# A change to a kernel

A Trainium2 kernel in raw Bass. Each change is traced through the code before it is run; then its result is given, and at the end why.

## The inputs

From the reference program:

~~~python
kernel_name = 'mk_gnn_resnorm_d2_gnn_r8_2a0757'
~~~

The reference program's inputs, by name, type and shape:

~~~text
x: float32 [12500, 128]
src: int32 [200000]
dst: int32 [200000]
edge_attr_128: float32 [200000, 128]
L0_gnn_W_l: float32 [128, 128]
L0_gnn_W_r: float32 [128, 128]
L0_gnn_att: float32 [4, 32]
L0_gnn_bias: float32 [128]
L0_gnn_ln_gamma: float32 [128]
L0_gnn_ln_beta: float32 [128]
L1_gnn_W1: float32 [128, 128]
L1_gnn_b1: float32 [128]
L1_gnn_W2: float32 [128, 128]
L1_gnn_b2: float32 [128]
~~~

## The kernel

This version passes the check below. Parts that the changes do not touch are left out, as marked.

~~~python
from contextlib import ExitStack
import concourse.bass as bass
from concourse import mybir
F32 = mybir.dt.float32
I32 = mybir.dt.int32
ALU = mybir.AluOpType
ACT = mybir.ActivationFunctionType
AX = mybir.AxisListType
P = 128
D = 128
H = 4
C = D // H
T = 8
G = P * T
U = 4
UP = 10
R = 5
HC = C + 1
WC = H * HC + H
NA = 48
DW = D + H
PITCH = 144
BIG = 2.0 ** 112
GAT_SLOPE, MLP_SLOPE, EPS = 0.2, 0.01, 1e-5
SOFT_LINKS = 5
EXTRA = 0
LAST = 2
REAL = 12500
SPAN = 2 * P
LAG = 1
BACK = 3
AHEAD = 1
class Group:
    def __init__(self, j, c, u=U):
        self.j, self.c, self.u = j, c, u
    def __add__(self, n):
        return Group(self.j, self.c + n, self.u)
    def times(self, a, b=0):
        return a * self.c + b if self.j is None else self.j * (self.u * a) + (a * self.c + b)
    def use(self, a, b, ring=U):
        at = a * (self.c // ring) + b
        return at if self.j is None else self.j * (a * (self.u // ring)) + at
    def at_least(self, n):
        return self.j is not None or self.c >= n
# ... lines 45 to 54 left out
def sweep(eng, groups, step, ends=None, layer=0, back=1):
# ... lines 56 to 67 left out
def walk(eng, tag, groups, step, back, extra=0, wants=()):
# ... lines 69 to 95 left out
def wait_alone(eng, waits, sem, value):
    eng.wait_ge(sem, value)
    eng.sem_inc(waits, 1)
class Chain:
    def __init__(self, eng, sem):
        self.eng, self.sem, self.base, self.n = eng, sem, 0, 0
    def at(self, base, n=0):
        self.base, self.n = base, n
    def mark(self, ins):
        self.n += 1
        ins.then_inc(self.sem, 1)
    def link(self, ins):
        self.mark(ins)
        self.eng.wait_ge(self.sem, self.base + self.n)
def build(nc, a, out, edges, groups, blocks):
# ... lines 111 to 116 left out
    with ctx:
# ... lines 118 to 123 left out
        sums_table = nc.dram_tensor("sums_table", (nodes + P, WC), F32, kind="Internal").ap()
        e_table = nc.dram_tensor("e_table", (nodes, H), F32, kind="Internal").ap()
        x1_table = nc.dram_tensor("x1_table", (nodes, D), F32, kind="Internal").ap()
        rows = [sb(f"rows{s}", [P, T, PITCH]) for s in range(U)]
        ident = sb("ident", [P, P])
# ... lines 129 to 138 left out
        bias, gamma, beta, b2 = (sb(n, [P, D]) for n in ("bias", "gamma", "beta", "b2"))
# ... lines 140 to 150 left out
        spots = groups // U + LAST
        homes = sb("homes", [1, spots + 2], I32)
# ... lines 153 to 167 left out
        logits, fwd, run = (sb(n, [P, H * T]) for n in ("logits", "fwd", "run"))
# ... lines 169 to 194 left out
        pool_waits, pe_waits, v_waits, sp_waits, act_waits = (
            nc.alloc_semaphore(n) for n in ("pool_waits", "pe_waits", "v_waits", "sp_waits", "act_waits"))
        sems = {}
        def S(name):
            if name not in sems:
                sems[name] = nc.alloc_semaphore(name)
            return sems[name]
        def end_phase(*kept):
            ending = [n for n in sems if n not in kept]
            nc.clear_and_free_semaphores([sems[n] for n in ending])
            nc.all_engine_barrier()
            for n in ending:
                del sems[n]
# ... lines 208 to 228 left out
        def heads_of(t):
            return t.rearrange("p b (h c) -> p b h c", h=H)
        def two(t):
            return t[:, :].unsqueeze(1).to_broadcast([P, 2, D])
# ... lines 233 to 237 left out
                def load(q):
                    if q.at_least(2 * R):
                        sp.wait_ge(S("x_taken"), q.times(1, 1 - 2 * R))
                    s = q.c % (2 * R)
                    sp.dma_start(ring_x[s], x_pair[q.times(1)]).then_inc(S(f"x_in{s}"), 16)
# ... lines 243 to 340 left out
                def link(ins):
                    nonlocal done
                    done += 1
                    ins.then_inc(S("node_chain"), 1)
                    v.wait_ge(S("node_chain"), done)
# ... lines 346 to 416 left out
        SET = 1864
        room = sums[:, :, :].rearrange("p b k -> p (b k)")
        msets = room[:, 3 * groups * T:3 * groups * T + (1 + LAST) * SET].rearrange("p (f w) -> p f w", w=SET)
        at_x, at_xl, at_sums, at_pair, at_tmp, at_stat = 0, 256, 520, 792, 808, 816
        at_agg, at_self, at_norm, at_out = 840, 1096, 1352, 1608
        def piece(k, at, width=2 * D):
            return msets[:, k, at:at + width]
        def in_two(t):
            return t.rearrange("p (b d) -> p b d", b=2)
        def sums_of(k0, k1):
            return msets[:, k0:k1, at_sums:at_sums + 2 * WC].rearrange("p f (b k) -> p f b k", b=2)
        def pair_of_weights(k0, k1):
            return msets[:, k0:k1, at_pair:at_pair + 4 * H].rearrange("p f (k b) -> p f k b", k=2)
        flat_h = [t[:, :, :].rearrange("p t d -> p (t d)") for t in ph]
        sum_bank = [flat_h[1][:, 0:2 * D], flat_h[1][:, 0:2 * D], flat_h[0][:, 0:2 * D], pT1[:, 0:2 * D]]
        out_of_bank = [flat_h[1][:, 512:512 + 2 * D], flat_h[1][:, 512:512 + 2 * D], flat_h[0][:, 512:512 + 2 * D], pT2[:, 0:2 * D]]
        def at_rows(table, eng, start, width):
            at = eng.snap(start, min_val=0, max_val=nodes - SPAN)
            return bass.AP(table.tensor, at * width, [[2 * width, P], [1, 2 * width]])
        def load_rows(eng, start, k, landed):
            for at, table, width in ((at_x, a["x"], D), (at_xl, xl_table, DW), (at_pair + 2 * H, e_table, H)):
                eng.dma_start(piece(k, at, 2 * width), at_rows(table, eng, start, width)).then_inc(S(landed), 16)
        def stats_at(k0, k1):
            return msets[:, k0:k1, at_stat:at_stat + 24].rearrange("p f (b s) -> p f b s", b=2)
        def merge_phase(g):
# ... lines 442 to 460 stand in the diff
            sp.dma_start(dst_near[s][:, :], bass.AP(a["dst"].tensor, g.times(G), [[T, P], [1, T + 2]]))\
              .then_inc(S(f"near_in0{s}"), 16)
# ... lines 463 to 469 left out
        with nc.Block() as block:
            @block.sync
            def _(sp):
                base, n, n_more, home = (sp.alloc_register(r) for r in ("sp_base", "sp_n", "sp_n_more", "sp_home"))
# ... lines 474 to 477 left out
                def step(g, near):
                    if g.j is None and g.c >= groups:
                        return
                    if merge_phase(g) == 3:
                        m = merge_of(g)
                        sp.load([home], homes[0:1, bass.ds(m.times(1), 1)])
                        wait_alone(sp, sp_waits, S("e_out"), 16)
                        wait_alone(sp, sp_waits, S("m_residual"), m.times(1, 1))
# ... lines 486 to 488 left out
                    span = near(g)
                    sp.dma_start(xr_win[s][:, :], window(span[0])).then_inc(S(f"xr_in{s}"), 16)
                    sp.reg_mov(base, span[0])
                    def further():
                        sp.reg_add(base, base, P)
                        sp.reg_add(n_more, n_more, 1)
                        wait_alone(sp, sp_waits, S("xr_more_used"), sp.snap(n_more, min_val=1, max_val=1 << 20))
                        sp.dma_start(xr_more[:, :], window(base)).then_inc(S("xr_more_in"), 16)
                    further_windows(sp, n, span, further)
# ... lines 498 to 504 stand in the diff
                for s in range(BACK):
                    sp.wait_ge(S(f"rows_free0{s}"), groups // U + 1)
                    sp.dma_start(src_idx[s][:, :], bass.AP(a["src"].tensor, s * G, [[T, P], [1, T]]))\
                      .then_inc(S(f"src_in1{s}"), 16)
            @block.gpsimd
            def _(pool):
                with pool.Fori(0, groups // U) as j:
                    for s in range(U):
                        wait_alone(pool, pool_waits, S(f"src_in0{s}"), j * 16 + 16)
                        wait_alone(pool, pool_waits, S(f"rows_free0{s}"), j + 1)
                        for t in range(T):
                            pool.indirect_dma_start(rows[s][:, t, 0:DW], None, xl_table[:, :],
                                                    bass.IndirectOffsetOnAxis(ap=src_idx[s][:, t:t + 1], axis=0))\
                                .then_inc(S(f"gathered0{s}"), 16)
            @block.tensor
            def _(pe):
# ... lines 521 to 524 left out
                count = lambda r: pe.snap(r, min_val=1, max_val=1 << 20)
                pe.sem_inc(S("xr_more_used"), 1)
                pe.sem_inc(S("node_more_used"), 1)
                pe.sem_inc(S("edge_more_used"), 1)
                pe.sem_inc(S("m_residual"), 1)
# ... lines 530 to 556 left out
                def attend(g):
# ... lines 558 to 560 left out
                    for t in range(T):
                        if t % 4 == 0:
                            pe.wait_ge(S("relu_ready"), g.times(2, 1 + t // 4))
                        ins = pe.matmul(out_t[:, t, :], relu_h[0][:, t, :], att_heads[:, :], start=(t == 0), stop=(t == T - 1))
# ... lines 565 to 569 left out
                def sum_up(g, span):
                    w = wmsg[g.c % 2]
                    def visit(k):
                        pe.reg_add(n_win, n_win, 1)
                        for t in range(T):
                            ins = pe.matmul(pA[k][:, 0:WC], edge_of[k][:, t, :], w[:, t, :],
                                            start=(t == 0), stop=(t == T - 1))
                        return ins
                    def further():
                        pe.reg_add(n_sum, n_sum, 1)
                        wait_alone(pe, pe_waits, S("edge_more_made"), count(n_sum))
                        visit(1).then_inc(S("edge_more_used"), 1)
                        wait_alone(pe, pe_waits, S("edge_more_used"), count(n_sum) + 1)
                        pe.sem_inc(S("summed"), 1)
                        wait_alone(pe, pe_waits, S("win_ready"), count(n_win))
                    further_windows(pe, n, span, further)
                    pe.wait_ge(S("edge_of_made"), g.times(1, 1))
                    ins = visit(0)
                    if not (g.j is None and g.c + 2 >= groups):
                        ins = turn_pens(g + 2)
                    ins.then_inc(S("summed"), 1)
                def pick_last(g):
# ... lines 592 to 612 stand in the diff
                def step(g, near):
                    more = not (g.j is None and g.c >= groups)
                    beyond = not (g.j is None and g.c + 1 >= groups)
# ... lines 616 to 622 left out
                    if more:
# ... lines 624 to 626 left out
                        pe.transpose(pT1[0:H, P:2 * P], run_h[:, :, 0], ident[:, :]).then_inc(S("ends_across"), 1)
                    if beyond:
                        targets(g + 1, near(g + 1))
                    if more:
                        wait_alone(pe, pe_waits, S("carry_ready"), g.times(1, 1))
# ... lines 632 to 642 left out
                    if g.at_least(1):
                        pick_last(g + -1)
# ... lines 645 to 660 stand in the diff
                act.reg_mov(n_win, 0)
                act.reg_mov(n_out, 0)
                count = lambda r: act.snap(r, min_val=1, max_val=1 << 20)
                home = act.alloc_register("act_home")
                act.sem_inc(S("x1_out"), 16)
# ... lines 666 to 704 stand in the diff
                   .then_inc(S("win_out"), 16)
                def relu(g):
                    for half, k in enumerate(range(0, T, 4)):
# ... lines 708 to 714 left out
                def keep(g, span, between):
                    def visit(k):
                        act.reg_add(n_win, n_win, 1)
                        act.reg_add(n_out, n_out, 16)
                        act.wait_ge(S("summed"), count(n_win))
                        act.wait_ge(S("win_out"), count(n_out))
                        act.activation(win[:, :], pA[k][:, 0:WC], ACT.Copy).then_inc(S("win_ready"), 1)
                        if k == 0 and not (g.j is None and g.c + 2 >= groups):
                            take_pens()
                        if merge_phase(g + 1) == 1:
                            wait_alone(act, act_waits, S("m_sums_in"), merge_of(g + 1).times(16, 16))
                        act.wait_ge(S("win_ready"), count(n_win))
                        at = act.snap(node, min_val=0, max_val=nodes - 1)
# ... lines 728 to 754 left out
                def node_one_hot(g):
                    of = node_of[g.c % 2][:, :]
                    act.wait_ge(S("distance_made"), g.times(1, 1))
                    act.activation(of, of, ACT.Relu, scale=-1.0, bias=one[:, :]).then_inc(S("node_of_made"), 1)
                def step(g, near):
# ... lines 760 to 776 left out
                    def exp_now():
                        if not (g.j is None and g.c >= groups):
                            exponentials(g)
# ... lines 780 to 788 stand in the diff
                        exp_now()
                        act.wait_ge(S("first_turned"), 2)
# ... lines 791 to 794 left out
                    if merge_phase(g) == 4:
# ... lines 796 to 835 stand in the diff
                    "v_n", "v_n_hide", "v_n_hide_link", "v_n_sum", "v_n_sum_link"))
                for r in (n_hide, n_hide_link, n_sum, n_sum_link):
                    v.reg_mov(r, 0)
                count = lambda r: v.snap(r, min_val=1, max_val=1 << 20)
                for s in range(U):
                    v.sem_inc(S(f"rows_free0{s}"), 1)
                v.sem_inc(S("dst_taken0"), U)
                v.sem_inc(S("src_taken0"), U)
# ... lines 844 to 851 left out
                def further_one_hots(g, span):
                    s = g.c % U
                    first, ids = first_node[:, s:s + 1], dst_row[s][:, 1:1 + G].rearrange("n (p t) -> n p t", t=T)
                    def further():
                        v.reg_add(n_hide, n_hide, 1)
                        wait_alone(v, v_waits, S("node_of_made"), g.times(1, 1))
# ... lines 858 to 909 left out
                def edge_one_hot(g, span):
# ... lines 911 to 914 left out
                    one_hot = lambda k: v.tensor_tensor(edge_of[k][:, :, :], dst_rel[:, :].unsqueeze(2).to_broadcast([P, T, P]),
                                                        near_row.unsqueeze(1).to_broadcast([P, T, P]), ALU.is_equal)
                    def further():
# ... lines 918 to 920 left out
                        wait_alone(v, v_waits, S("edge_more_made"), count(n_sum))
                        v.tensor_scalar(dst_rel[:, :], dst_rel[:, :], -float(P), None, ALU.add)\
                         .then_inc(S("rel_chain"), 1)
                        wait_alone(v, v_waits, S("rel_chain"), count(n_sum))
                    further_windows(v, n, span, further)
                    one_hot(0).then_inc(S("edge_of_made"), 1)
                def shift(g):
# ... lines 928 to 935 left out
                    v.tensor_tensor(w[:, :, H * HC:WC], top[:, :, :].rearrange("p h t -> p t h"),
                                    is_last[g.c % 2][:, :].unsqueeze(2).to_broadcast([P, T, H]), ALU.mult)
                    v.tensor_tensor(shifted[:, :, T], from_f[:, :, 0], top[:, :, 0], ALU.subtract)
                    v.tensor_tensor(shifted[:, :, 0:T], by_head(logit), top[:, :, :], ALU.subtract)\
                     .then_inc(S("shifted_ready"), 1)
# ... lines 941 to 1038 stand in the diff
                def step(g, near):
                    last = g + -1
                    more = not (g.j is None and g.c >= groups)
# ... lines 1042 to 1074 left out
                    if phase == 1:
                        merge_weigh(m, 0, 1)
                    if phase == 2:
                        merge_root(m, 0, 1, "m_a")
# ... lines 1079 to 1092 stand in the diff
                        links[0] += 1
# ... lines 1094 to 1114 stand in the diff
        rel_all = rooms[:, 2 * groups * T:3 * groups * T].rearrange("p (g t) -> p g t", t=T)
        by_tile = [t[:, :].rearrange("p (t n) -> p t n", t=T) for t in node_of]
# ... lines 1117 to 1126 left out
        left = starts[:, windows:windows + 2]
        def in_range(g, n):
            return g.j is not None or 0 <= g.c < n
        with nc.Block() as block:
            @block.sync
            def _(sp):
                sp.dma_start(dst_all, bass.AP(a["dst"].tensor, 1, [[T, P], [G, groups], [1, T]])).then_inc(S("dsts_in"), 16)
                def rows_of(start):
                    at = sp.snap(start, min_val=0, max_val=nodes - P)
                    return bass.AP(x1_table.tensor, at * D, [[D, P], [1, D]])
                def load(g, parts=P):
                    s = g.c % U
                    sp.wait_ge(S("neigh_summed"), g.times(1, 1))
                    if g.at_least(BACK):
                        sp.dma_start(src_idx[s][:, :], bass.AP(a["src"].tensor, g.times(G), [[T, P], [1, T]]))\
                          .then_inc(S(f"src_in1{s}"), 16)
                    src = bass.AP(a["edge_attr"].tensor, g.times(G * D), [[T * D, parts], [1, T * D]])
                    sp.dma_start(attr[s][0:parts].rearrange("p t d -> p (t d)"), src).then_inc(S(f"attr_in{s}"), 16)
# ... lines 1145 to 1158 left out
            def _(pool):
                with pool.Fori(0, groups // U) as j:
                    for s in range(U):
                        wait_alone(pool, pool_waits, S(f"src_in1{s}"), j * 16 + 16)
                        for t in range(T):
                            pool.indirect_dma_start(rows[s][:, t, 0:D], None, x1_table[:, :],
                                                    bass.IndirectOffsetOnAxis(ap=src_idx[s][:, t:t + 1], axis=0))\
                                .then_inc(S(f"gathered1{s}"), 16)
            @block.tensor
            def _(pe):
# ... lines 1169 to 1377 left out
    groups = -(-edges // (U * G)) * U
# ... lines 1379 to 1387 left out
    for name, of in (("W_l", "L0_gnn_W_l"), ("W_r", "L0_gnn_W_r"), ("bias", "L0_gnn_bias"), ("gamma", "L0_gnn_ln_gamma"),
                     ("beta", "L0_gnn_ln_beta"), ("W1", "L1_gnn_W1"), ("b1", "L1_gnn_b1"), ("W2", "L1_gnn_W2"),
                     ("b2", "L1_gnn_b2")):
# ... lines 1391 to 1398 left out
~~~

## The check

Each version is built for the chip and then run in the instruction-level simulator with its race detector on. The run must end, and the outputs must be finite and agree with the reference within bounds. A version can fail by a data race, a semaphore race, a deadlock, NaN or inf, wrong values, a read of memory that it has not written, or a refusal by the build. The simulator fills memory that was never written with NaN and refuses most reads of bytes that still belong to an earlier tile.

## Change 1, to the kernel above

~~~diff
--- before.py
+++ after.py
@@ -442,19 +442,104 @@
             return 0 if not g.at_least(1) else (g.c - 1) % U + 1
         def merge_of(g):
             return Group(g.j, (g.c - 1) // U, 1)
-        final = Group(None, groups // U, 1)
+        sp_last, act_last = [], []
         neigh_t = xr[:, :, :].rearrange("p b d -> p (b d)")
         clear = -(-((blocks + 1) * P) // (groups // U))
-        def left_over(eng, tag, body, left, size):
-            span = [eng.alloc_register(f"{tag}_start"), eng.alloc_register(f"{tag}_count")]
+        def left_over(eng, tag, body, left, size, span=None):
             n, n16 = eng.alloc_register(f"{tag}_n"), eng.alloc_register(f"{tag}_n16")
-            eng.load(span, left)
+            if span is None:
+                span = [eng.alloc_register(f"{tag}_start"), eng.alloc_register(f"{tag}_count")]
+                eng.load(span, left)
             eng.reg_mov(n16, 16)
             def one_window():
                 body(span[0], lambda: eng.snap(n, min_val=1, max_val=1 << 20), lambda: eng.snap(n16, min_val=1, max_val=1 << 20))
                 eng.reg_add(span[0], span[0], size)
                 eng.reg_add(n16, n16, 16)
             further_windows(eng, n, span, one_window)
+        def add_up(pe, bank, parts):
+            for k, part in enumerate(parts):
+                ins = pe.matmul(bank, ident[:, :], part, start=(k == 0), stop=(k == len(parts) - 1))
+            return ins
+        def combine(pe, k):
+            return add_up(pe, in_two(sum_bank[k]), [in_two(piece(k, at_x)), two(bias), in_two(piece(k, at_agg)),
+                                                in_two(piece(k, at_self))])
+        def residual(pe, k):
+            return add_up(pe, in_two(out_of_bank[k]), [in_two(piece(k, at_x)), two(beta), in_two(piece(k, at_norm))])
+        def load_sums(act, start, k, landed):
+            act.dma_start(piece(k, at_sums, 2 * WC), at_rows(sums_table, act, start, WC)).then_inc(S(landed), 16)
+        def raise_pair(act, k0, k1):
+            both = msets[:, k0:k1, at_pair:at_pair + 4 * H]
+            return act.activation(both, both, ACT.Exp)
+        def scaled(act, k, of, bank):
+            st = piece(k, at_stat, 24).rearrange("p (b s) -> p b s", b=2)
+            for b in range(2):
+                ins = act.activation(in_two(of)[:, b, :], in_two(bank)[:, b, :], ACT.Identity,
+                                     bias=st[:, b, 10:11], scale=st[:, b, 9:10])
+            return ins
+        def guess(act, k0, k1, tag, n):
+            st = stats_at(k0, k1)
+            act.wait_ge(S(f"{tag}_var_eps"), n)
+            act.activation(st[:, :, :, 11], st[:, :, :, 8], ACT.Ln).then_inc(S(f"{tag}_log"), 1)
+            act.wait_ge(S(f"{tag}_log"), n)
+            act.activation(st[:, :, :, 9], st[:, :, :, 11], ACT.Exp, scale=-0.5).then_inc(S(f"{tag}_guess"), 1)
+        def weights_in(v, k0, k1, link):
+            su, pair = sums_of(k0, k1), pair_of_weights(k0, k1)
+            n = k1 - k0
+            den = su[:, :, :, 0:H * HC].rearrange("p f b (h k) -> p f b h k", k=HC)[:, :, :, :, C]
+            by_node = lambda t: t.rearrange("p f (b h) -> p f b h", b=2)
+            tmp, own, self_ = msets[:, k0:k1, at_tmp:at_tmp + 2 * H], pair[:, :, 0, :], pair[:, :, 1, :]
+            link(v.tensor_scalar(by_node(tmp), den, 0.0, -BIG, ALU.is_le, ALU.mult))
+            link(v.tensor_tensor(by_node(own), su[:, :, :, H * HC:WC], by_node(tmp), ALU.add))
+            link(v.tensor_tensor(tmp, own, self_, ALU.max))
+            return v.tensor_tensor(pair, pair, tmp.unsqueeze(2).to_broadcast([P, n, 2, 2 * H]), ALU.subtract)
+        def weights_out(v, k0, k1, link):
+            su, pair = sums_of(k0, k1), pair_of_weights(k0, k1)
+            n = k1 - k0
+            den = su[:, :, :, 0:H * HC].rearrange("p f b (h k) -> p f b h k", k=HC)[:, :, :, :, C]
+            by_node = lambda t: t.rearrange("p f (b h) -> p f b h", b=2)
+            tmp, own, self_ = msets[:, k0:k1, at_tmp:at_tmp + 2 * H], pair[:, :, 0, :], pair[:, :, 1, :]
+            link(v.tensor_tensor(by_node(tmp), den, by_node(own), ALU.mult))
+            link(v.tensor_tensor(tmp, tmp, self_, ALU.add))
+            link(v.reciprocal(tmp, tmp))
+            link(v.tensor_tensor(pair, pair, tmp.unsqueeze(2).to_broadcast([P, n, 2, 2 * H]), ALU.mult))
+        def weighted(v, k):
+            pair = pair_of_weights(k, k + 1)
+            spread = lambda i: pair[:, 0, i, :].rearrange("p (b h) -> p b h", b=2).unsqueeze(3).to_broadcast([P, 2, H, C])
+            num = sums_of(k, k + 1)[:, 0, :, 0:H * HC].rearrange("p b (h k) -> p b h k", k=HC)[:, :, :, 0:C]
+            v.tensor_tensor(heads_of(in_two(piece(k, at_agg))), num, spread(0), ALU.mult)
+            own = piece(k, at_xl, 2 * DW).rearrange("p (b d) -> p b d", b=2)[:, :, 0:D]
+            return v.tensor_tensor(heads_of(in_two(piece(k, at_self))), heads_of(own), spread(1), ALU.mult)
+        def stats_of(v, k, bank):
+            st = piece(k, at_stat, 24).rearrange("p (b s) -> p b s", b=2)
+            for b in range(2):
+                ins = v.bn_stats(st[:, b, 0:6], in_two(bank)[:, b, :])
+            return ins
+        def variances(v, k0, k1, tag, n):
+            wait_alone(v, v_waits, S(f"{tag}_stats"), n)
+            for k in range(k0, k1):
+                st = piece(k, at_stat, 24).rearrange("p (b s) -> p b s", b=2)
+                for b in range(2):
+                    ins = v.bn_aggr(st[:, b, 6:8], st[:, b, 0:6])
+            ins.then_inc(S(f"{tag}_var"), 1)
+            st = stats_at(k0, k1)
+            v.wait_ge(S(f"{tag}_var"), n)
+            v.tensor_scalar(st[:, :, :, 8], st[:, :, :, 7], EPS, None, ALU.add).then_inc(S(f"{tag}_var_eps"), 1)
+        def statistics(v, k, bank, tag, n):
+            stats_of(v, k, bank).then_inc(S(f"{tag}_stats"), 1)
+            variances(v, k, k + 1, tag, n)
+        def refine(v, k0, k1, tag, n):
+            st = stats_at(k0, k1)
+            guess, square = st[:, :, :, 9], st[:, :, :, 11]
+            v.wait_ge(S(f"{tag}_guess"), n)
+            v.tensor_tensor(square, guess, guess, ALU.mult).then_inc(S(f"{tag}_square"), 1)
+            v.wait_ge(S(f"{tag}_square"), n)
+            v.scalar_tensor_tensor(square, square, -0.5, st[:, :, :, 8], ALU.mult, ALU.mult).then_inc(S(f"{tag}_error"), 1)
+            v.wait_ge(S(f"{tag}_error"), n)
+            v.scalar_tensor_tensor(guess, square, 1.5, guess, ALU.add, ALU.mult).then_inc(S(f"{tag}_root"), 1)
+            v.wait_ge(S(f"{tag}_root"), n)
+            return v.scalar_tensor_tensor(st[:, :, :, 10], st[:, :, :, 6], -1.0, guess, ALU.mult, ALU.mult)
+        def by_gamma(v, k):
+            return v.tensor_tensor(in_two(piece(k, at_norm)), in_two(sum_bank[k]), two(gamma), ALU.mult)
         def load_group(sp, g):
             s = g.c % U
             sp.wait_ge(S("dst_taken0"), g.times(1, 1))
@@ -498,7 +583,7 @@
                     if not (g.j is None and g.c + AHEAD >= groups):
                         load_sources(sp, g + AHEAD)
                 sweep(sp, groups, step, spans)
-                last_homes = [sp.alloc_register(f"sp_home{k}") for k in range(LAST)]
+                last_homes = sp_last[:] = [sp.alloc_register(f"sp_home{k}") for k in range(LAST)]
                 sp.load(last_homes, homes[0:1, spots - LAST:spots])
                 for k in range(LAST):
                     load_rows(sp, last_homes[k], 1 + k, "last_rows_in")
@@ -592,21 +677,12 @@
                     wait_alone(pe, pe_waits, S("win_ready"), count(n_win))
                     pe.matmul(pick, last_node[:, g.c % U:g.c % U + 1], win[:, :], start=True, stop=True)\
                       .then_inc(S("picked"), 1)
-                def add_up(bank, parts):
-                    for k, part in enumerate(parts):
-                        ins = pe.matmul(bank, ident[:, :], part, start=(k == 0), stop=(k == len(parts) - 1))
-                    return ins
-                def combine(k):
-                    return add_up(in_two(sum_bank[k]), [in_two(piece(k, at_x)), two(bias), in_two(piece(k, at_agg)),
-                                                        in_two(piece(k, at_self))])
-                def residual(k):
-                    return add_up(in_two(out_of_bank[k]), [in_two(piece(k, at_x)), two(beta), in_two(piece(k, at_norm))])
-                def merge_combine(m, k, f=0):
-                    pe.wait_ge(S("m_agg"), m.times(1, 1 + f))
-                    combine(k).then_inc(S("m_added"), 1)
-                def merge_residual(m, k, f=0):
-                    pe.wait_ge(S("m_gamma"), m.times(1, 1 + f))
-                    residual(k).then_inc(S("m_residual"), 1)
+                def merge_combine(m, k):
+                    pe.wait_ge(S("m_agg"), m.times(1, 1))
+                    combine(pe, k).then_inc(S("m_added"), 1)
+                def merge_residual(m, k):
+                    pe.wait_ge(S("m_gamma"), m.times(1, 1))
+                    residual(pe, k).then_inc(S("m_residual"), 1)
                 for _ in range(24):
                     pe.matmul(pA[0][:, 0:P], ident[:, :], ident[:, :], start=True, stop=True)
                 pe.matmul(pA[1][:, 256:512], ident[:, :], w_lr[:, 0:256], start=True, stop=True)
@@ -645,16 +721,6 @@
                     if merge_phase(g) == 3:
                         merge_residual(merge_of(g), 0)
                 sweep(pe, groups, step, spans)
-                for f in range(LAST):
-                    merge_combine(final, 1 + f, f)
-                for f in range(LAST):
-                    merge_residual(final, 1 + f, f)
-                def rest_products(start, n, n16):
-                    wait_alone(pe, pe_waits, S("rest_agg"), n())
-                    combine(0).then_inc(S("rest_added"), 1)
-                    wait_alone(pe, pe_waits, S("rest_gamma"), n())
-                    residual(0).then_inc(S("rest_residual"), 1)
-                left_over(pe, "pe0l", rest_products, homes[:, spots:spots + 2], SPAN)
             @block.scalar
             def _(act):
                 n, n_win, n_out, node = (act.alloc_register(r) for r in ("act_n", "act_n_win", "act_n_out", "act_node"))
@@ -666,39 +732,22 @@
                 act.load([home], homes[0:1, 0:1])
                 act.dma_start(e_table.rearrange("(q p b) h -> p q (b h)", p=P, b=2),
                               e_self[:, :, :].rearrange("p (q b) h -> p q (b h)", b=2)).then_inc(S("e_out"), 16)
-                def load_sums(start, k, landed):
-                    act.dma_start(piece(k, at_sums, 2 * WC), at_rows(sums_table, act, start, WC)).then_inc(S(landed), 16)
                 def merge_load(m):
                     wait_alone(act, act_waits, S("win_out"), count(n_out) + 16)
-                    load_sums(home, 0, "m_sums_in")
+                    load_sums(act, home, 0, "m_sums_in")
                 def next_home(m):
                     act.load([home], homes[0:1, bass.ds(m.times(1, 1), 1)])
-                def raise_pair(k0, k1):
-                    both = msets[:, k0:k1, at_pair:at_pair + 4 * H]
-                    return act.activation(both, both, ACT.Exp)
                 def merge_exp(m, k0, k1):
                     act.wait_ge(S("m_exp_in"), m.times(1, 1))
-                    raise_pair(k0, k1).then_inc(S("m_exp"), 1)
-                def scaled(k, of, bank):
-                    st = piece(k, at_stat, 24).rearrange("p (b s) -> p b s", b=2)
-                    for b in range(2):
-                        ins = act.activation(in_two(of)[:, b, :], in_two(bank)[:, b, :], ACT.Identity,
-                                             bias=st[:, b, 10:11], scale=st[:, b, 9:10])
-                    return ins
-                def guess(k0, k1, tag, n):
-                    st = stats_at(k0, k1)
-                    act.wait_ge(S(f"{tag}_var_eps"), n)
-                    act.activation(st[:, :, :, 11], st[:, :, :, 8], ACT.Ln).then_inc(S(f"{tag}_log"), 1)
-                    act.wait_ge(S(f"{tag}_log"), n)
-                    act.activation(st[:, :, :, 9], st[:, :, :, 11], ACT.Exp, scale=-0.5).then_inc(S(f"{tag}_guess"), 1)
+                    raise_pair(act, k0, k1).then_inc(S("m_exp"), 1)
                 def merge_scale(m, k):
                     act.wait_ge(S("m_a_offset"), m.times(1, 1))
-                    scaled(k, sum_bank[k], sum_bank[k]).then_inc(S("m_a_normed"), 1)
-                def merge_out(m, k, start, f=0):
+                    scaled(act, k, sum_bank[k], sum_bank[k]).then_inc(S("m_a_normed"), 1)
+                def merge_out(m, k, start):
                     act.wait_ge(S("m_b_offset"), m.times(1, 1))
-                    act.wait_ge(S("x1_out"), m.times(16, 16 + 16 * f))
-                    scaled(k, piece(k, at_out), out_of_bank[k]).then_inc(S("m_b_normed"), 1)
-                    wait_alone(act, act_waits, S("m_b_normed"), m.times(1, 1 + f))
+                    act.wait_ge(S("x1_out"), m.times(16, 16))
+                    scaled(act, k, piece(k, at_out), out_of_bank[k]).then_inc(S("m_b_normed"), 1)
+                    wait_alone(act, act_waits, S("m_b_normed"), m.times(1, 1))
                     act.dma_start(at_rows(x1_table, act, start, D), piece(k, at_out)).then_inc(S("x1_out"), 16)
                 zeros = bass.AP(sums_table.tensor, 0, [[WC, P], [P * WC, blocks + 1], [1, WC]])
                 act.dma_start(zeros, win[:, :].unsqueeze(1).to_broadcast([P, blocks + 1, WC]))\
@@ -780,9 +829,9 @@
                         if merge_phase(g) == 1:
                             merge_exp(merge_of(g), 0, 1)
                         if merge_phase(g) == 2:
-                            guess(0, 1, "m_a", merge_of(g).times(1, 1))
+                            guess(act, 0, 1, "m_a", merge_of(g).times(1, 1))
                         if merge_phase(g) == 4:
-                            guess(0, 1, "m_b", merge_of(g).times(1, 1))
+                            guess(act, 0, 1, "m_b", merge_of(g).times(1, 1))
                     if g.at_least(1):
                         keep(g + -1, near(g + -1), exp_now)
                     else:
@@ -796,40 +845,12 @@
                         merge_out(merge_of(g), 0, home)
                         next_home(merge_of(g))
                 sweep(act, groups, step, spans)
-                last_homes = [act.alloc_register(f"act_home{k}") for k in range(LAST)]
+                last_homes = act_last[:] = [act.alloc_register(f"act_home{k}") for k in range(LAST)]
                 act.load(last_homes, homes[0:1, spots - LAST:spots])
                 act.reg_add(n_out, n_out, 16)
                 wait_alone(act, act_waits, S("win_out"), count(n_out))
                 for f in range(LAST):
-                    load_sums(last_homes[f], 1 + f, "m_sums_in")
-                merge_exp(final, 1, 1 + LAST)
-                guess(1, 1 + LAST, "m_a", final.times(1, 1))
-                for f in range(LAST):
-                    merge_scale(final, 1 + f)
-                guess(1, 1 + LAST, "m_b", final.times(1, 1))
-                for f in range(LAST):
-                    merge_out(final, 1 + f, last_homes[f], f)
-                wait_alone(act, act_waits, S("x1_out"), 16 * spots + 16)
-                n64 = act.alloc_register("act_n64")
-                act.reg_mov(n64, 64)
-                def rest_scales(start, n, n16):
-                    load_rows(act, start, 0, "rest_rows_in")
-                    load_sums(start, 0, "rest_rows_in")
-                    wait_alone(act, act_waits, S("rest_rows_in"), act.snap(n64, min_val=64, max_val=1 << 20))
-                    act.reg_add(n64, n64, 64)
-                    act.sem_inc(S("rest_ready"), 1)
-                    wait_alone(act, act_waits, S("rest_exp_in"), n())
-                    raise_pair(0, 1).then_inc(S("rest_exp"), 1)
-                    guess(0, 1, "rest_a", n())
-                    wait_alone(act, act_waits, S("rest_a_offset"), n())
-                    scaled(0, sum_bank[0], sum_bank[0]).then_inc(S("rest_a_normed"), 1)
-                    guess(0, 1, "rest_b", n())
-                    wait_alone(act, act_waits, S("rest_b_offset"), n())
-                    scaled(0, piece(0, at_out), out_of_bank[0]).then_inc(S("rest_b_normed"), 1)
-                    wait_alone(act, act_waits, S("rest_b_normed"), n())
-                    act.dma_start(at_rows(x1_table, act, start, D), piece(0, at_out)).then_inc(S("rest_out"), 16)
-                    wait_alone(act, act_waits, S("rest_out"), n16())
-                left_over(act, "act0l", rest_scales, homes[:, spots:spots + 2], SPAN)
+                    load_sums(act, last_homes[f], 1 + f, "last_sums_in")
             @block.vector
             def _(v):
                 n, n_hide, n_hide_link, n_sum, n_sum_link = (v.alloc_register(r) for r in (
@@ -941,98 +962,28 @@
                     wait_alone(v, v_waits, S("shifted_ready"), g.times(1, 1))
                     assert soft.n == SOFT_LINKS
                 merging = Chain(v, S("merge_chain"))
-                def weights_in(k0, k1, link):
-                    su, pair = sums_of(k0, k1), pair_of_weights(k0, k1)
-                    n = k1 - k0
-                    den = su[:, :, :, 0:H * HC].rearrange("p f b (h k) -> p f b h k", k=HC)[:, :, :, :, C]
-                    by_node = lambda t: t.rearrange("p f (b h) -> p f b h", b=2)
-                    tmp, own, self_ = msets[:, k0:k1, at_tmp:at_tmp + 2 * H], pair[:, :, 0, :], pair[:, :, 1, :]
-                    link(v.tensor_scalar(by_node(tmp), den, 0.0, -BIG, ALU.is_le, ALU.mult))
-                    link(v.tensor_tensor(by_node(own), su[:, :, :, H * HC:WC], by_node(tmp), ALU.add))
-                    link(v.tensor_tensor(tmp, own, self_, ALU.max))
-                    return v.tensor_tensor(pair, pair, tmp.unsqueeze(2).to_broadcast([P, n, 2, 2 * H]), ALU.subtract)
-                def weights_out(k0, k1, link):
-                    su, pair = sums_of(k0, k1), pair_of_weights(k0, k1)
-                    n = k1 - k0
-                    den = su[:, :, :, 0:H * HC].rearrange("p f b (h k) -> p f b h k", k=HC)[:, :, :, :, C]
-                    by_node = lambda t: t.rearrange("p f (b h) -> p f b h", b=2)
-                    tmp, own, self_ = msets[:, k0:k1, at_tmp:at_tmp + 2 * H], pair[:, :, 0, :], pair[:, :, 1, :]
-                    link(v.tensor_tensor(by_node(tmp), den, by_node(own), ALU.mult))
-                    link(v.tensor_tensor(tmp, tmp, self_, ALU.add))
-                    link(v.reciprocal(tmp, tmp))
-                    link(v.tensor_tensor(pair, pair, tmp.unsqueeze(2).to_broadcast([P, n, 2, 2 * H]), ALU.mult))
-                def weighted(k):
-                    pair = pair_of_weights(k, k + 1)
-                    spread = lambda i: pair[:, 0, i, :].rearrange("p (b h) -> p b h", b=2).unsqueeze(3).to_broadcast([P, 2, H, C])
-                    num = sums_of(k, k + 1)[:, 0, :, 0:H * HC].rearrange("p b (h k) -> p b h k", k=HC)[:, :, :, 0:C]
-                    v.tensor_tensor(heads_of(in_two(piece(k, at_agg))), num, spread(0), ALU.mult)
-                    own = piece(k, at_xl, 2 * DW).rearrange("p (b d) -> p b d", b=2)[:, :, 0:D]
-                    return v.tensor_tensor(heads_of(in_two(piece(k, at_self))), heads_of(own), spread(1), ALU.mult)
-                def stats_of(k, bank):
-                    st = piece(k, at_stat, 24).rearrange("p (b s) -> p b s", b=2)
-                    for b in range(2):
-                        ins = v.bn_stats(st[:, b, 0:6], in_two(bank)[:, b, :])
-                    return ins
-                def variances(k0, k1, tag, n):
-                    wait_alone(v, v_waits, S(f"{tag}_stats"), n)
-                    for k in range(k0, k1):
-                        st = piece(k, at_stat, 24).rearrange("p (b s) -> p b s", b=2)
-                        for b in range(2):
-                            ins = v.bn_aggr(st[:, b, 6:8], st[:, b, 0:6])
-                    ins.then_inc(S(f"{tag}_var"), 1)
-                    st = stats_at(k0, k1)
-                    v.wait_ge(S(f"{tag}_var"), n)
-                    v.tensor_scalar(st[:, :, :, 8], st[:, :, :, 7], EPS, None, ALU.add).then_inc(S(f"{tag}_var_eps"), 1)
-                def statistics(k, bank, tag, n):
-                    stats_of(k, bank).then_inc(S(f"{tag}_stats"), 1)
-                    variances(k, k + 1, tag, n)
-                def refine(k0, k1, tag, n):
-                    st = stats_at(k0, k1)
-                    guess, square = st[:, :, :, 9], st[:, :, :, 11]
-                    v.wait_ge(S(f"{tag}_guess"), n)
-                    v.tensor_tensor(square, guess, guess, ALU.mult).then_inc(S(f"{tag}_square"), 1)
-                    v.wait_ge(S(f"{tag}_square"), n)
-                    v.scalar_tensor_tensor(square, square, -0.5, st[:, :, :, 8], ALU.mult, ALU.mult).then_inc(S(f"{tag}_error"), 1)
-                    v.wait_ge(S(f"{tag}_error"), n)
-                    v.scalar_tensor_tensor(guess, square, 1.5, guess, ALU.add, ALU.mult).then_inc(S(f"{tag}_root"), 1)
-                    v.wait_ge(S(f"{tag}_root"), n)
-                    return v.scalar_tensor_tensor(st[:, :, :, 10], st[:, :, :, 6], -1.0, guess, ALU.mult, ALU.mult)
-                def by_gamma(k):
-                    return v.tensor_tensor(in_two(piece(k, at_norm)), in_two(sum_bank[k]), two(gamma), ALU.mult)
                 def merge_in(m, k0, k1):
                     merging.at(m.times(7))
-                    if k0 == 0:
-                        wait_alone(v, v_waits, S("m_rows_in"), m.times(48, 48))
-                    else:
-                        v.wait_ge(S("last_rows_in"), 48 * LAST)
+                    wait_alone(v, v_waits, S("m_rows_in"), m.times(48, 48))
                     v.wait_ge(S("m_sums_in"), m.times(16, 16 * (k1 - k0)))
-                    weights_in(k0, k1, merging.link).then_inc(S("m_exp_in"), 1)
+                    weights_in(v, k0, k1, merging.link).then_inc(S("m_exp_in"), 1)
                 def merge_weigh(m, k0, k1):
                     merging.at(m.times(7), 3)
                     v.wait_ge(S("m_exp"), m.times(1, 1))
-                    weights_out(k0, k1, merging.link)
+                    weights_out(v, k0, k1, merging.link)
                     for k in range(k0, k1):
-                        weighted(k).then_inc(S("m_agg"), 1)
+                        weighted(v, k).then_inc(S("m_agg"), 1)
                 def merge_stats(m, k, tag):
                     if tag == "m_a":
                         v.wait_ge(S("m_added"), m.times(1, 1))
                     else:
                         v.wait_ge(S("m_residual"), m.times(1, 2))
-                    statistics(k, sum_bank[k] if tag == "m_a" else out_of_bank[k], tag, m.times(1, 1))
+                    statistics(v, k, sum_bank[k] if tag == "m_a" else out_of_bank[k], tag, m.times(1, 1))
                 def merge_root(m, k0, k1, tag):
-                    refine(k0, k1, tag, m.times(1, 1)).then_inc(S(f"{tag}_offset"), 1)
-                def last_stats(tag):
-                    for f in range(LAST):
-                        if tag == "m_a":
-                            v.wait_ge(S("m_added"), final.times(1, 1 + f))
-                        else:
-                            v.wait_ge(S("m_residual"), final.times(1, 2 + f))
-                        ins = stats_of(1 + f, sum_bank[1 + f] if tag == "m_a" else out_of_bank[1 + f])
-                    ins.then_inc(S(f"{tag}_stats"), 1)
-                    variances(1, 1 + LAST, tag, final.times(1, 1))
-                def merge_gamma(m, k, f=0):
-                    v.wait_ge(S("m_a_normed"), m.times(1, 1 + f))
-                    by_gamma(k).then_inc(S("m_gamma"), 1)
+                    refine(v, k0, k1, tag, m.times(1, 1)).then_inc(S(f"{tag}_offset"), 1)
+                def merge_gamma(m, k):
+                    v.wait_ge(S("m_a_normed"), m.times(1, 1))
+                    by_gamma(v, k).then_inc(S("m_gamma"), 1)
                 def clear_neighbours(m):
                     n = (blocks + 1) * P - m.c * clear if m.j is None else clear
                     v.tensor_copy(neigh_t[:, bass.ds(m.times(clear), min(n, clear))], zero[:, :].to_broadcast([P, min(n, clear)]))
@@ -1079,14 +1030,102 @@
                     if phase == 4:
                         merge_root(m, 0, 1, "m_b")
                 sweep(v, groups, step, spans)
-                merge_in(final, 1, 1 + LAST)
-                merge_weigh(final, 1, 1 + LAST)
-                last_stats("m_a")
-                merge_root(final, 1, 1 + LAST, "m_a")
+                v.wait_ge(S("last_rows_in"), 48 * LAST)
                 for f in range(LAST):
-                    merge_gamma(final, 1 + f, f)
-                last_stats("m_b")
-                merge_root(final, 1, 1 + LAST, "m_b")
+                    v.tensor_tensor(in_two(piece(1 + f, at_norm)), in_two(piece(1 + f, at_x)), two(bias), ALU.add)
+                for f in range(LAST):
+                    v.tensor_tensor(in_two(piece(1 + f, at_out)), in_two(piece(1 + f, at_x)), two(beta), ALU.add)
+        end_phase("last_rows_in", "last_sums_in", "x1_out", *[f"src_in1{s}" for s in range(BACK)])
+        def of_last(at):
+            return msets[:, 1:1 + LAST, at:at + 2 * D]
+        def last_pieces():
+            return [(1 + f, b) for f in range(LAST) for b in range(2)]
+        def stat_of(k, b):
+            return piece(k, at_stat, 24).rearrange("p (b s) -> p b s", b=2)[:, b, :]
+        def row_of(k, at, b):
+            return in_two(piece(k, at))[:, b, :]
+        with nc.Block() as block:
+            @block.sync
+            def _(sp):
+                for f in range(1, LAST):
+                    wait_alone(sp, sp_waits, S("last_made"), 1 + f)
+                    sp.dma_start(at_rows(x1_table, sp, sp_last[f], D), piece(1 + f, at_out)).then_inc(S("x1_out"), 16)
+            @block.tensor
+            def _(pe):
+                def rest_products(start, n, n16):
+                    wait_alone(pe, pe_waits, S("rest_agg"), n())
+                    combine(pe, 0).then_inc(S("rest_added"), 1)
+                    wait_alone(pe, pe_waits, S("rest_gamma"), n())
+                    residual(pe, 0).then_inc(S("rest_residual"), 1)
+                left_over(pe, "pe0l", rest_products, homes[:, spots:spots + 2], SPAN)
+            @block.scalar
+            def _(act):
+                span = [act.alloc_register(f"act0l_{n}") for n in ("start", "count")]
+                act.load(span, homes[:, spots:spots + 2])
+                act.wait_ge(S("last_exp_in"), 1)
+                raise_pair(act, 1, 1 + LAST).then_inc(S("last_exp"), 1)
+                guess(act, 1, 1 + LAST, "last_a", 1)
+                guess(act, 1, 1 + LAST, "last_b", 1)
+                wait_alone(act, act_waits, S("last_made"), 1)
+                act.dma_start(at_rows(x1_table, act, act_last[0], D), piece(1, at_out)).then_inc(S("x1_out"), 16)
+                wait_alone(act, act_waits, S("x1_out"), 16 * spots + 16)
+                n64 = act.alloc_register("act_n64")
+                act.reg_mov(n64, 64)
+                def rest_scales(start, n, n16):
+                    load_rows(act, start, 0, "rest_rows_in")
+                    load_sums(act, start, 0, "rest_rows_in")
+                    wait_alone(act, act_waits, S("rest_rows_in"), act.snap(n64, min_val=64, max_val=1 << 20))
+                    act.reg_add(n64, n64, 64)
+                    act.sem_inc(S("rest_ready"), 1)
+                    wait_alone(act, act_waits, S("rest_exp_in"), n())
+                    raise_pair(act, 0, 1).then_inc(S("rest_exp"), 1)
+                    guess(act, 0, 1, "rest_a", n())
+                    wait_alone(act, act_waits, S("rest_a_offset"), n())
+                    scaled(act, 0, sum_bank[0], sum_bank[0]).then_inc(S("rest_a_normed"), 1)
+                    guess(act, 0, 1, "rest_b", n())
+                    wait_alone(act, act_waits, S("rest_b_offset"), n())
+                    scaled(act, 0, piece(0, at_out), out_of_bank[0]).then_inc(S("rest_b_normed"), 1)
+                    wait_alone(act, act_waits, S("rest_b_normed"), n())
+                    act.dma_start(at_rows(x1_table, act, start, D), piece(0, at_out)).then_inc(S("rest_out"), 16)
+                    wait_alone(act, act_waits, S("rest_out"), n16())
+                left_over(act, "act0l", rest_scales, homes[:, spots:spots + 2], SPAN, span)
+            @block.vector
+            def _(v):
+                last = Chain(v, S("last_chain"))
+                def inverse_root(tag, after):
+                    for k, b in last_pieces():
+                        ins = v.bn_stats(stat_of(k, b)[:, 0:6], row_of(k, after, b))
+                    ins.then_inc(S(f"{tag}_stats"), 1)
+                    variances(v, 1, 1 + LAST, tag, 1)
+                    st = stats_at(1, 1 + LAST)
+                    v.wait_ge(S(f"{tag}_guess"), 1)
+                    last.link(v.tensor_tensor(st[:, :, :, 11], st[:, :, :, 9], st[:, :, :, 9], ALU.mult))
+                    last.link(v.scalar_tensor_tensor(st[:, :, :, 11], st[:, :, :, 11], -0.5, st[:, :, :, 8], ALU.mult, ALU.mult))
+                    last.link(v.scalar_tensor_tensor(st[:, :, :, 9], st[:, :, :, 11], 1.5, st[:, :, :, 9], ALU.add, ALU.mult))
+                v.wait_ge(S("last_sums_in"), 16 * LAST)
+                weights_in(v, 1, 1 + LAST, last.link).then_inc(S("last_exp_in"), 1)
+                v.wait_ge(S("last_exp"), 1)
+                weights_out(v, 1, 1 + LAST, last.link)
+                for k in range(1, LAST):
+                    weighted(v, k)
+                last.link(weighted(v, LAST))
+                last.link(v.tensor_tensor(of_last(at_agg), of_last(at_agg), of_last(at_self), ALU.add))
+                last.link(v.tensor_tensor(of_last(at_agg), of_last(at_agg), of_last(at_norm), ALU.add))
+                inverse_root("last_a", at_agg)
+                for k, b in last_pieces():
+                    ins = v.scalar_tensor_tensor(row_of(k, at_self, b), row_of(k, at_agg, b), stat_of(k, b)[:, 6:7],
+                                                 gamma[:, :], ALU.subtract, ALU.mult)
+                last.link(ins)
+                for k, b in last_pieces():
+                    ins = v.scalar_tensor_tensor(row_of(k, at_agg, b), row_of(k, at_self, b), stat_of(k, b)[:, 9:10],
+                                                 row_of(k, at_out, b), ALU.mult, ALU.add)
+                last.link(ins)
+                inverse_root("last_b", at_agg)
+                for k, b in last_pieces():
+                    ins = v.tensor_scalar(row_of(k, at_out, b), row_of(k, at_agg, b), stat_of(k, b)[:, 6:7],
+                                          stat_of(k, b)[:, 9:10], ALU.subtract, ALU.mult)
+                    if b == 1:
+                        ins.then_inc(S("last_made"), 1)
                 def rest_steps(start, n, n16):
                     links = [0]
                     def link(ins):
@@ -1094,21 +1133,20 @@
                         ins.then_inc(S(f"rest_link{links[0]}"), 1)
                         wait_alone(v, v_waits, S(f"rest_link{links[0]}"), n())
                     wait_alone(v, v_waits, S("rest_ready"), n())
-                    link(weights_in(0, 1, link))
+                    link(weights_in(v, 0, 1, link))
                     v.sem_inc(S("rest_exp_in"), 1)
                     wait_alone(v, v_waits, S("rest_exp"), n())
-                    weights_out(0, 1, link)
-                    weighted(0).then_inc(S("rest_agg"), 1)
+                    weights_out(v, 0, 1, link)
+                    weighted(v, 0).then_inc(S("rest_agg"), 1)
                     wait_alone(v, v_waits, S("rest_added"), n())
-                    statistics(0, sum_bank[0], "rest_a", n())
-                    refine(0, 1, "rest_a", n()).then_inc(S("rest_a_offset"), 1)
+                    statistics(v, 0, sum_bank[0], "rest_a", n())
+                    refine(v, 0, 1, "rest_a", n()).then_inc(S("rest_a_offset"), 1)
                     wait_alone(v, v_waits, S("rest_a_normed"), n())
-                    by_gamma(0).then_inc(S("rest_gamma"), 1)
+                    by_gamma(v, 0).then_inc(S("rest_gamma"), 1)
                     wait_alone(v, v_waits, S("rest_residual"), n())
-                    statistics(0, out_of_bank[0], "rest_b", n())
-                    refine(0, 1, "rest_b", n()).then_inc(S("rest_b_offset"), 1)
+                    statistics(v, 0, out_of_bank[0], "rest_b", n())
+                    refine(v, 0, 1, "rest_b", n()).then_inc(S("rest_b_offset"), 1)
                 left_over(v, "v0l", rest_steps, homes[:, spots:spots + 2], SPAN)
-        end_phase(*[f"src_in1{s}" for s in range(BACK)])
         stat = [sb(f"stat{s}", [P, 2, 12]) for s in range(R)]
         rooms = room
         dst_all = rooms[:, groups * T:2 * groups * T].bitcast(I32).rearrange("p (g t) -> p g t", t=T)
~~~

### Trace

1. The diff, in order.
- Hunk 1: `final` goes. `sp_last`, `act_last` appear. `left_over` takes an optional `span`. The helpers move out of the engine functions and take the engine as an argument.
- Sync: `sp_last[:]` keeps the home registers.
- Tensor: the final `merge_combine`/`merge_residual` and `rest_products` leave the first block.
- Scalar: the final merge and the rest leave the first block. The two `load_sums` now count on `last_sums_in`.
- Vector: the final merge leaves. `at_norm = x + bias` and `at_out = x + beta` are made for pieces 1 and 2.
- New: `end_phase(...)`, then a second Block. The last merge runs on Vector with Scalar, and outputs go through act (f=0) and sp (f=1) on `x1_out`.
- The old `end_phase` after this work is removed.

2. Helpers. Is any call left with an old signature? `guess(act, ...)`, `raise_pair(act, ...)`, `scaled(act, ...)`, `weights_in(v, ...)`, `statistics(v, ...)`, `refine(v, ...)`, `by_gamma(v, k)` and `combine(pe, k)` all match. `v_waits` and `msets` are in the enclosing scope. `last_homes = sp_last[:] = [...]` fills the outer list. Closed.

3. The first block's tail on Vector. `v.wait_ge(S("last_rows_in"), 48 * LAST)` asks for 96; `load_rows` issues three DMAs of 16 for each of two pieces, 96 in all. Only the full count is waited for, so the rows have landed. `bias` and `beta` are now read by Vector. PE reads of them in the sweep precede `m_added` and `m_residual`, on which Vector waits, so those constants are ordered too. `at_norm` spans 1352 to 1608 and `at_out` 1608 to 1864 = `SET`. In bounds.

4. `end_phase` with kept names. `last_rows_in`, `last_sums_in`, `x1_out` and `src_in1*` are kept, and the last three are the ones with DMAs possibly in flight. `m_sums_in` is no longer raised at the tail. `win_out` is waited to its last count before `load_sums`. No cleared semaphore among the printed ones has an increment outstanding. The clear stands ahead of `nc.all_engine_barrier()`, which in the passing code is safe only if Block exit already joins the engines; the exit code is not printed.

5. The removed later `end_phase`. Could the gather of `x1_table` in the next Block start early? Act finishes the second Block only after `wait_alone(act, act_waits, S("x1_out"), 16 * spots + 16)` and any rest writes, and the join at Block exit carries that to pool. `rest_*` and `last_*` stay in `sems`; whether a later name repeats one is in omitted lines. The next Block's `dst_all` lies in `room` columns `groups*T` to `2*groups*T`, and `msets` begins at `3*groups*T`, so no bytes are shared.

6. Vector chain in the second Block. `last_sums_in` 32 = two loads. `weights_in` links three times (1, 2, 3) and raises `last_exp_in`. Act raises the pair and gives `last_exp`. `weights_out` links four (4 to 7). `weighted(1)` is not linked, `weighted(2)` is (8), and Vector is strict FIFO, so both results precede the wait. The two adds link 9 and 10. `inverse_root("last_a")` raises `last_a_stats` on the last of four `bn_stats`, then runs `variances`, act's `guess`, and links 11, 12, 13. Each read follows a wait.

7. Arithmetic. `(agg - mean) * gamma`, then `* root + (x + beta)`, is the former gamma, offset and residual sum. The second normalisation `(agg - mean) * root` equals the former `scaled`, whose bias was `-mean * root`. Pointer scalars `[:, 6:7]` and `[:, 9:10]` are fp32 `[P,1]`, which the Trainium skill allows on Vector, and both have the same dtype. `last_b` reuses columns 9 and 11 only after link 15, so act does not overwrite a live value. Values close.

8. `last_made`. Vector increments once per piece at `b == 1`: 1 after piece 1, 2 after piece 2. Act waits 1 and sends piece 1; sp waits `1 + f` = 2 and sends piece 2. SBUF reads are ordered after their writers.

9. `x1_out` count. Start 16, one per sweep merge (`groups // U`), two last: 16 + 16·(groups//U + 2) = 16·spots + 16. It is the total, so no partial fill meets it. Semaphore question closed.

10. DRAM destination order. The old `merge_out` had `act.wait_ge(S("x1_out"), m.times(16, 16 + 16 * f))`: f=0 waited for every sweep output, f=1 also for f=0's landing. Which wait replaces this? In the new block, act's `dma_start(at_rows(x1_table, act, act_last[0], D), ...)` waits only on `last_made` 1, and sp's only on `last_made` 2. `x1_out` is read only afterwards. So the two writes are on two queues with nothing between them, and the last sweep merge's DMA need not have landed either. The Trainium skill says DMAs are ordered only by waiting on the earlier completion semaphore.

11. Do the destinations share rows? Each covers `SPAN` = 256 rows from its home, and `at_rows` bounds the start by `nodes - SPAN`. There are `groups // U + 2` homes. If nodes is `REAL` = 12500, 48 whole windows reach 12288, and a further one must start at 12244, sharing rows 12244 to 12287 with its predecessor at 12032. A home repeated at the bound shares all 256 rows. The lines that fill `homes` are left out, so overlap is not certain. The bound, and two spare homes past one per U groups, point to it. Equal bytes do not make the two writes ordered.

12. Remaining places. Rest work is issued after the full `x1_out` wait, so piece 0's output is free. PE's banks in `rest_products` see only PE, act and Vector through the `rest_*` waits. `span` is loaded before use. All close.

13. Weighing. Engine work, counts and lifetimes hold. The exposed place is the pair of writes to `x1_table` for the last homes, whose former order through `x1_out` is gone; when the windows overlap, as the bound on starts suggests, the detector should meet two unordered DRAM writes. The forecast is a data race, with doubt because the home computation is omitted.

Verdict before the run: it fails with a data race (chance of passing: 42 in 100).

### Result

The version failed with a data race.

~~~text
RaceCondition: Single-core race (core 0)
WRITE(x1_table) without proper synchronization with prior op WRITE(x1_table) that updates x1_out to 816, but this WRITE only waited on x1_out >= 800. Both are SDMA packets (numbered per (queue, engine) ring, over the whole run, in the order their producers registered them): prior is packets on HWDGE queue of Activation (qActDynamicHW) engines 0,1,2,3,4,5,6,7,8,9,10,11,12,13,14,15 (#314 on engine 0); current is packets on HWDGE queue of SP (qSPDynamicHW) engines 0,1,2,3,4,5,6,7,8,9,10,11,12,13,14,15 (#1092 on engine 0): different DMA queues, and nothing but a waited semaphore orders packets acr [cut]
Prior Instruction I-4762 : ACT DMACopy out=[dt.float32@x1_table_set:R[Activation_tmp_4760][[256, 128], [1, 256]], R64[Activation_bcreg1_lo:Activation_bcreg1_hi]] in=[dt.float32@sums_set+8176:[[13600, 128], [1, 256]], R64[Activation_bcreg1_lo:Activation_bcreg1_hi]] queue=qActDynamicHW mode=Copy oob_is_err=True cce_op=AluOpType.bypass single_packet=False ant_dge_precooked=True  update:S[x1_out]+=16
Current Instruction I-4709 :  SP DMACopy out=[dt.float32@x1_table_set:R[SP_tmp_4707][[256, 128], [1, 256]], R64[SP_bcreg1_lo:SP_bcreg1_hi]] in=[dt.float32@sums_set+10040:[[13600, 128], [1, 256]], R64[SP_bcreg1_lo:SP_bcreg1_hi]] queue=qSPDynamicHW mode=Copy oob_is_err=True cce_op=AluOpType.bypass single_packet=False ant_dge_precooked=True  update:S[x1_out]+=16
~~~

## Trying a fix

Step 10 found this: Activation's write of piece 1 (offset 8176) raises `x1_out` to 816, while SP's write of piece 2 (offset 10040) is ordered only behind 800. SP needs 816 first; Activation's own write gets the former 800 wait back. The queue note is cut.

~~~diff
--- before.py
+++ after.py
@@ -1050,4 +1050,5 @@
                 for f in range(1, LAST):
                     wait_alone(sp, sp_waits, S("last_made"), 1 + f)
+                    wait_alone(sp, sp_waits, S("x1_out"), 16 * (spots - 1 + f))
                     sp.dma_start(at_rows(x1_table, sp, sp_last[f], D), piece(1 + f, at_out)).then_inc(S("x1_out"), 16)
             @block.tensor
@@ -1068,4 +1069,5 @@
                 guess(act, 1, 1 + LAST, "last_b", 1)
                 wait_alone(act, act_waits, S("last_made"), 1)
+                wait_alone(act, act_waits, S("x1_out"), 16 * (spots - 1))
                 act.dma_start(at_rows(x1_table, act, act_last[0], D), piece(1, at_out)).then_inc(S("x1_out"), 16)
                 wait_alone(act, act_waits, S("x1_out"), 16 * spots + 16)
~~~

The offsets give `groups` = 196, so `spots` is 51. Activation waits 800 (16 at the start, 49 sweep merges), its write makes 816, SP waits 816 and makes 832, the total already awaited. No count includes a later increment, and the waits form no cycle. The doubt left is the rest work and the later phase, which the stopped run may not have reached, and the unprinted reuse of semaphore names. Chance of passing: 85 in 100.

The patched version passed the check.

The run confirms the cure in the simulator, not on a chip: SP's write now waits until Activation's has landed. It gives up the overlap of those two writes; the change's split over two queues stays. The wait for 800 on Activation restores the old order, but no run tested it alone, so its need is unproven: the message credits SP with that count and names no race between Activation's write and a sweep merge's. The printed code shows no other place to mend.

## Why change 1 failed

The rule is in the message ("nothing but a waited semaphore orders packets") and on the Trainium skill's page on DMA: a write that must follow an earlier DMA's write on a different queue needs a waited semaphore that shows the earlier write has landed, such as that DMA's completion count. Before the change, `16 + 16 * f` in `merge_out` supplied it. The new `last_made` is a Vector count; it says that the data is ready, not that the other write has landed.

On a chip (not run) harm is unlikely: any shared rows are computed twice from the same finished sums by the same steps, so either order leaves the same bytes. The code that fills `homes` is left out.

The trace in hindsight. The forecast of a data race was right, and step 10 decided it. One clause there, "the last sweep merge's DMA need not have landed either", does not fit the message for SP's write: the count credited to SP, 16 + 16·49, covers every sweep output.

Step 9's total agrees: 16·51 + 16 = 832. Step 11's overlap rested on the left-out filling of `homes`; the message shows only register addresses, so which rows meet stays unseen. Step 4's Block exit also rested on unprinted code; no error arose there, and the patched version keeps it. The links in step 6 and the sums in step 3 recount correctly.

To carry over. When two DMA writes to one DRAM table can share rows, on one queue or on two, look for a wait on the earlier write's completion count, such as the old code carried; here a wait on the producer of the data, `last_made`, did not replace it.
